# A change to a kernel

A Trainium2 kernel in raw Bass. Each change is traced through the code before it is run; then its result is given, and at the end why.

## The inputs

From the reference program:

~~~python
kernel_name = 'mk_adaln_attn_ffn_d1_seqx_r8_1b65b6'
~~~

The reference program's inputs, by name, type and shape:

~~~text
x: float32 [4, 256, 128]
cond_1024: float32 [4, 128]
L0_cond_w_q: float32 [128, 128]
L0_cond_b_q: float32 [128]
L0_cond_w_k: float32 [128, 128]
L0_cond_b_k: float32 [128]
L0_cond_w_v: float32 [128, 128]
L0_cond_b_v: float32 [128]
L0_cond_w_o: float32 [128, 128]
L0_cond_b_o: float32 [128]
L0_cond_w_f1: float32 [128, 512]
L0_cond_b_f1: float32 [512]
L0_cond_w_f2: float32 [512, 128]
L0_cond_b_f2: float32 [128]
L0_cond_w_ada: float32 [128, 768]
L0_cond_b_ada: float32 [768]
L0_attn_W_dq: float32 [128, 32]
L0_attn_W_uq: float32 [32, 128]
L0_attn_W_dkv: float32 [128, 32]
L0_attn_W_uk: float32 [32, 128]
L0_attn_W_uv: float32 [32, 128]
L0_attn_W_o: float32 [128, 128]
L0_cond2_Wx: float32 [128, 512]
L0_cond2_Wh: float32 [128, 512]
L0_cond2_b: float32 [512]
L0_ffn_w1: float32 [128, 512]
L0_ffn_b1: float32 [512]
L0_ffn_w2: float32 [512, 128]
L0_ffn_b2: float32 [128]
~~~

## The kernel

This version passes the check below. Parts that the changes do not touch are left out, as marked.

~~~python
import math
from contextlib import ExitStack
import concourse.bass as bass
from concourse import mybir
ALU = mybir.AluOpType
ACT = mybir.ActivationFunctionType
AX = mybir.AxisListType
F32 = mybir.dt.float32
F16 = mybir.dt.float16
BF16 = mybir.dt.bfloat16
B, S, D, H = 4, 256, 128, 16
HD = D // H
FF = 512
P = 128
HALVES = S // P
TILES = B * HALVES
GROUP = 4
NG = H // GROUP
FC = FF // P
VP = 32
HEAD_COLS = GROUP * (HD + 1)
LN_EXP = "natural_log_exp_and_others"
TANH_EXP = "exp_and_others"
EPS = 1e-7
MAX_TANH_ARG = 1.0 - 1e-5
CLIP = math.atanh(0.9999899864196777)
LN_EPS = 1e-6
TINY = EPS * EPS
SERIES_TO = 0.25
def _beta(a, b):
    return math.exp(math.lgamma(a) + math.lgamma(b) - math.lgamma(a + b))
HEADS_UP = _beta(HD / 2, 0.5) / _beta(D / 2, 0.5)
SCALE = 1.0 / math.sqrt(HD)
MASKED = -1e30
QK_SCALE = 1024.0
SLOTS = 4
# ... lines 37 to 39 left out
SMALL_COLS = 27
STEPS = 32
CHUNKS = S // STEPS
QB = STEPS
H_SCALE = 2.0
ROUNDER = 1.5 * 2.0 ** 13
SMALLEST = 1e-20
W_SCALE = 16.0
SLAB_POOL = H
SQUARES_TO_F2 = 8
A_SCALE = H_SCALE * W_SCALE
BF16_PARTS = 3
BIAS_ROWS = BF16_PARTS * 4
def adaln_attention_lstm_ffn(nc, x, cond, w_q, b_q, w_k, b_k, w_v, b_v, w_o, b_o, w_f1, b_f1, w_f2, b_f2,
                             w_ada, b_ada, W_dq, W_uq, W_dkv, W_uk, W_uv, W_o, Wx, Wh, b_g, w1, b1, w2, b2, out):
    with ExitStack() as ctx:
        def sb(name, shape, dt=F32):
            return ctx.enter_context(nc.sbuf_tensor(name, shape, dt))
        def ps(name, shape, dt=F32):
            return ctx.enter_context(nc.psum_tensor(name, shape, dt))
        def sem(name):
            return ctx.enter_context(nc.semaphore(name))
        ident = sb("ident", [P, P])
# ... lines 63 to 67 left out
        condT = sb("condT", [P, B])
# ... lines 69 to 79 left out
        wd = sb("wd", [P, 2, 32])
        wu = sb("wu", [64, 2, D])
        w_mla = sb("w_mla", [P, 3, D])
        wo_m = sb("wo_m", [P, D])
        wx = sb("wx", [P, 4, D])
        wh = sb("wh", [P, 4, D])
        bg = sb("bg", [1, 4, D])
        bg_rows = sb("bg_rows", [BIAS_ROWS, D], BF16)
        gate_cols = sb("gate_cols", [BIAS_ROWS, STEPS, 4, B], BF16)
        wox = sb("wox", [P, 4, D])
        wha = sb("wha", [P, 4, D], F16)
        whb = sb("whb", [P, 4, D], F16)
        whn = sb("whn", [P, 4, D], F16)
# ... lines 93 to 99 left out
        tb = sb("tb", [P, TILES, D])
# ... lines 101 to 104 left out
        q_tm = sb("q_tm", [P, 3, TILES, H, HD])
# ... lines 106 to 118 left out
        VD_FROM = H * B * S // 2 + B * S
# ... lines 120 to 131 left out
        mx8 = sb("mx8", [P, 2, 2 * GROUP])
        head_of = sb("head_of", [P, H])
        key_block = sb("key_block", [P, GROUP])
        gate_sel = sb("gate_sel", [BIAS_ROWS, 4])
        small = sb("small", [P, SMALL_COLS, TILES])
        st6 = sb("st6", [P, TILES, 6])
        mv = sb("mv", [P, TILES, 2])
        nq = sb("nq", [P, 3, 3 * TILES])
        hn_x = tb[:].rearrange("p t n -> p (t n)")[:, 0:3 * TILES * H]
        hn_t = tb[:].rearrange("p t n -> p (t n)")[:, 512:512 + 3 * TILES * H]
        mx = sb("mx", [P, 2, GROUP])
        pt_mla = q_sq[:].rearrange("p a t h d -> p (a t h d)")[:, 1024:2048].rearrange("p (a n) -> p a n", a=2)
        q_tm_flat = q_tm[:].rearrange("p a t h d -> p (a t h d)")
        wdT = q_tm_flat[0:64, 0:P]
        woT = q_tm_flat[:, P:2 * P]
        bg_parts = p_mla[0:1].rearrange("p a n -> p (a n)").bitcast(BF16)[:, 0:BIAS_ROWS * D].rearrange("p (r n) -> p r n", n=D)
        keep = sb("keep", [P, 2, B])
        emit = sb("emit", [P, 2, B])
        cell_f = sb("cell_f", [P, 2, B, 4])
        cell_a = sb("cell_a", [P, 2, B, 4])
        cell = sb("cell", [P, 2, B, 4])
        hid_f = sb("hid_f", [P, 2, B, 5])
        hid_a = sb("hid_a", [P, 2, B, 5])
        hid = sb("hid", [P, 2, B, 5], F16)
        h0 = sb("h0", [P, B])
        hist = v_tm[:].rearrange("p t n -> p (t n)").rearrange("p (t b) -> p t b", b=B)
        gel = ta[:].rearrange("p (a f) n -> p a f n", a=2)
        o_sb = tb[:, 0:2, :]
        xT = big[:, H * B * S // 2:H * B * S // 2 + B * S]
        oT = qT[:].rearrange("p t n -> p (t n)")
        bank = ps("bank", [P, 8, 512])
# ... lines 163 to 166 left out
        ld_mla = sem("ld_mla")
        ld_rnn = sem("ld_rnn")
# ... lines 169 to 171 left out
        selectors = sem("selectors")
        gate_cols_ready = sem("gate_cols_ready")
# ... lines 174 to 189 left out
        ada_ready = [sem("ada_msa_ready"), sem("ada_rest_ready")]
# ... lines 191 to 239 left out
        wd_turned = sem("wd_turned")
        wdT_ready = sem("wdT_ready")
        w_mla_mm = sem("w_mla_mm")
        w_mla_ready = sem("w_mla_ready")
# ... lines 244 to 268 left out
        wo_turned = sem("wo_turned")
        woT_ready = sem("woT_ready")
        wox_mm = sem("wox_mm")
        wox_ready = sem("wox_ready")
        x_turned = sem("x_turned")
        xT_ready = sem("xT_ready")
        w_ready = sem("w_ready")
# ... lines 276 to 295 left out
        def doubled(a):
            return a.unsqueeze(2).to_broadcast([P, TILES * H, 2, HD])
# ... lines 298 to 300 left out
        def row(a):
            return a.rearrange("(a n) -> a n", a=1)
        def spread(a, n=P):
            return row(a).partition_broadcast(n).rearrange("p a n -> p (a n)")
        def column(a, c):
            return a.rearrange("(c p) -> p c", c=c)
        def flat(a):
            return a.rearrange("p t n -> p (t n)")
        UNITS = [(0, 2 * i, None) for i in range(2)]
        UNITS += [(c, g, range(b, b + n)) for c in range(1, CHUNKS) for n in [B if c < GROUP else B // 2] for g in range(NG) for b in range(0, B, n)]
        FIRST_UNITS = 2
        SHADOW_UNITS = len(UNITS) - FIRST_UNITS
        def closes(m):
            return m == len(UNITS) - 1 or UNITS[m + 1][0] > UNITS[m][0]
        units_until = [sum(c <= k for c, _, _ in UNITS) for k in range(CHUNKS)]
        ADA_PARTS = ((0, 2 * D), (2 * D, 6 * D))
        REST_BANK = (6, 7, 0, 1)
        INPUT_STEPS = [*range(10, 16), *range(26, 31)]
        ZERO_STEPS = [7, 8]
        SHADOW_FROM = 3
        def unit_at(t, lag):
            m, w = divmod(t - SHADOW_FROM - lag, 3)
            return FIRST_UNITS + m if w == 0 and 0 <= m < SHADOW_UNITS else None
        FFN_FROM = 146
        FFN_EVERY = 14
        PIECES = [(c, 0, P) for c in range(CHUNKS - 1)] + [(CHUNKS - 1, 0, P - VP), (CHUNKS - 1, P - VP, P)]
        LAST = len(PIECES) - 1
        FFN_STEPS = [FFN_FROM + FFN_EVERY * c for c in range(CHUNKS - 1)] + [S - VP // B]
        ffn_of = {t0 + i: (p, i) for p, t0 in enumerate(FFN_STEPS) for i in range(min(FFN_EVERY, S - t0))}
        NO_PIECE = (LAST, S)
        UP_AT = ({i: range(i, i + 1) for i in range(FC)}, {i: range(2 * i, 2 * i + 2) for i in range(2)})
        GELU_AT = ({i + FC: range(i, i + 1) for i in range(FC)}, {2: range(FC)})
        DOWN_AT = ({i + 4: range(i, i + 1) for i in range(FC + 2)}, {2: range(0, 2), 3: range(2, 4), 4: range(4, 6)})
        RESULT_AT = (11, 7)
        def squeezed(p):
            return int(p == LAST - 1)
        def keep_bank(c):
            return bank[:, 3, (c % 4) * P:(c % 4 + 1) * P].rearrange("p (t b) -> p t b", b=B)
        def emit_bank(c):
            return bank[:, 5, (c % 4) * P:(c % 4 + 1) * P].rearrange("p (t b) -> p t b", b=B)
        def new_bank(c):
            return bank[:, 6 + c // 2 % 2, (c % 2) * 2 * P:(c % 2 + 1) * 2 * P].rearrange("p (t g b) -> p t g b", g=2, b=B)
        def up_bank(c):
            return bank[:, c % 2, :]
        def down_bank(c):
            return bank[:, 2, c % 2 * D:(c % 2 + 1) * D]
        def keys_of(m):
            return QB * (UNITS[m][0] + 1)
        PROJ = [("turn", 1, 0), ("turn", 1, 1), ("q", 1, 0), ("q", 1, 1), ("k", 1, 0), ("k", 1, 1),
                ("v", 1, 0), ("v", 1, 1)]
        PROJ_MM = {3 * i + 2: i for i in range(len(PROJ))}
        PROJ_COPY = {3 * i + 4: i for i in range(len(PROJ))}
# ... lines 353 to 358 left out
        def _(sp):
# ... lines 360 to 404 left out
            for c in range(1, CHUNKS):
# ... lines 406 to 411 left out
                for h in [r * GROUP + g for g in range(NG) for r in range(GROUP)]:
                    rows = slice(h * HD, (h + 1) * HD)
                    r, g = divmod(h, GROUP)
                    sp.dma_start(qz[rows, c % 2, :, g, QB * r:QB * r + QB], q_tokens[rows, c]).then_inc(qz_fill[c % 2][g], 16)
                if c in (1, GROUP):
                    f = c // GROUP
# ... lines 418 to 434 left out
        def _(pool):
            nc.gpsimd.memset(ident[:], 0.0).then_inc(consts, 1)
            nc.gpsimd.memset(mask[:], 0.0).then_inc(consts, 1)
            nc.gpsimd.memset(ones[:], 1.0).then_inc(consts, 1)
# ... lines 439 to 446 left out
            pool.wait_ge(consts, 4 + B)
            nc.gpsimd.tensor_copy(batch_of, ident[0:B, 0:B].unsqueeze(2).to_broadcast([B, B, P])).then_inc(batch_ready, 1)
            nc.gpsimd.tensor_copy(identb[:], ident[:]).then_inc(consts, 1)
            nc.gpsimd.tensor_copy(identh[:], ident[:]).then_inc(consts, 1)
            for h in range(SLAB_POOL):
                ins = nc.gpsimd.memset(slab_words[:, h, :], 0.0)
# ... lines 453 to 461 left out
            nc.gpsimd.memset(vm[:, :, :, HD:HD + 1], 1.0).then_inc(ones_ready, 1)
            pool.wait_ge(w_ready, 4)
            bias = bg[:].rearrange("a g n -> a (g n)")
            for i in range(BF16_PARTS):
# ... lines 466 to 468 left out
                if i < BF16_PARTS - 1:
                    nc.gpsimd.tensor_tensor(bias, bias, part, ALU.subtract).then_inc(bias_part, 1)
                    pool.wait_ge(bias_part, 2 * i + 2)
            pool.wait_ge(w_ready, 8)
            nc.gpsimd.tensor_tensor(whb[:], wh[:], wha[:], ALU.subtract).then_inc(w_ready, 1)
            pool.wait_ge(f1_mm, 1)
            for b in range(B):
# ... lines 476 to 479 left out
        def _(act):
# ... lines 481 to 483 left out
            def col(k):
                return small[:, k, :]
            def cols(k, n):
                return small[:, k:k + n, :]
            def root(a, y):
                taken[0] += 1
                act.wait_ge(roots_in, taken[0])
                nc.scalar.activation(y, a, ACT.Ln).then_inc(act_ch, 1)
                taken[1] += 1
                act.wait_ge(act_ch, taken[1])
                nc.scalar.activation(y, y, ACT.Exp, scale=-0.5).then_inc(roots_out, 1)
            def squared(src):
                for k in range(2):
                    taken[2] += 1
                    act.wait_ge(sq_in, taken[2])
                    ts = slice(TILES // 2 * k, TILES // 2 * (k + 1))
                    nc.scalar.activation(flat(tb[:, ts]), flat(src[:, ts]), ACT.Square).then_inc(sq_out, 1)
            def front_root(k):
                root(col(ARG), col(ROOT))
                act.wait_ge(ratio_ready, k)
                nc.scalar.activation(col(LN_PLUS), col(ARG), ACT.Ln, bias=1.0)
                nc.scalar.activation(col(LN_MINUS), col(ARG), ACT.Ln, bias=1.0, scale=-1.0).then_inc(ln_ready, 1)
            def join_roots(k, src):
                for i in range(2):
                    taken[2] += 1
                    act.wait_ge(sq_in, taken[2])
                    for t in range(B * i, B * i + B):
                        ins = nc.scalar.activation(a_sq[:, t], ta[:, t], ACT.Square, accum_out=small[:, A_SQ, t:t + 1])
                    ins.then_inc(sq_out, 1)
                    act.wait_ge(w_in, 2 * (k - 1) + i + 1)
                    nc.scalar.activation(flat(tb[:, B * i:B * i + B]), flat(v_tm[:, B * i:B * i + B]), ACT.Square).then_inc(w_sq_out, 1)
                root(cols(T_A, 2), cols(A_ROOT, 2))
                nc.scalar.preload_act_table_set(TANH_EXP)
                act.wait_ge(tanh_in, k)
                nc.scalar.activation(col(TANH_N), col(U_NORM), ACT.Tanh).then_inc(tanh_out, 1)
                act.wait_ge(x_weight_ready, k)
                for t in range(TILES):
                    nc.scalar.activation(tb[:, t], src[:, t], ACT.Copy, scale=small[:, X_WEIGHT, t:t + 1]).then_inc(x_part, 1)
            nc.scalar.preload_act_table_set(LN_EXP)
            act.wait_ge(consts, 4)
# ... lines 524 to 531 left out
            act.wait_ge(cond_t, 1)
            nc.scalar.activation(condT[:], bank[:, 0, 0:B], ACT.Copy).then_inc(cond_ready, 1)
            for k, (a, z) in enumerate(ADA_PARTS):
                act.wait_ge(ada_rows_mm, k + 1)
                nc.scalar.activation(ada_rows[:, a:z], bank[0:B, 5 + k, 0:z - a], ACT.Copy).then_inc(ada_rows_ready, 1)
            front_root(1)
            def ada_low(i):
                act.wait_ge(ada_mm, i + 1)
                nc.scalar.activation(ada[:, 2 * i:2 * i + 2, 0:2, :], bank[:, 1 + i, :].rearrange("p (b s d) -> p b s d", b=2, d=D), ACT.Copy).then_inc(ada_ready[0], 1)
            def ada_rest(b):
                act.wait_ge(ada_mm, 2 + b + 1)
                nc.scalar.activation(ada[:, b, 2:6, :], bank[:, REST_BANK[b], :].rearrange("p (s d) -> p s d", d=D), ACT.Copy).then_inc(ada_ready[1], 1)
            for i in range(2):
                ada_low(i)
            root(col(ARG), col(ROOT))
            for b in range(2):
                ada_rest(b)
            squared(v_tm)
            for k in range(2):
                act.wait_ge(v_turned, k + 1)
                nc.scalar.activation(vT[:, 4 * k:4 * k + 4, :].rearrange("p t n -> p (t n)"), bank[:, k, :], ACT.Copy).then_inc(vT_ready, 1)
            root(col(GUARDED), col(V_FACTOR))
            for t in range(TILES):
                act.wait_ge(qkv_ready, t + 1)
                nc.scalar.activation(q_sq[:, :, t].rearrange("p a h d -> p a (h d)"),
                                     q_tm[:, :, t].rearrange("p a h d -> p a (h d)"), ACT.Square).then_inc(squares, 1)
            root(hn_x, hn[:].rearrange("p a t h -> p (a t h)"))
            root(nq[:, 1, :], nq[:, 0, :])
            for b in range(2, B):
                ada_rest(b)
            act.wait_ge(qk_scaled, 1)
            nc.scalar.activation(q_pair[:, :, 0:2, :], doubled(qk_f[:, 0:TILES * H, :]), ACT.Copy).then_inc(q_high, 1)
            act.wait_ge(qk_scaled, 2)
            nc.scalar.activation(k_pair[:, :, 0:SLOTS:2, :], doubled(qk_f[:, TILES * H:2 * TILES * H, :]), ACT.Copy).then_inc(k_high, 1)
            for g in range(NG):
                act.wait_ge(q_turned, g + 1)
                nc.scalar.activation(qS[:, g, :], bank[:, NG + g, :].bitcast(F16), ACT.Copy).then_inc(qT_ready, 1)
            for w in range(2 * B * NG):
                act.wait_ge(score_mm, w + 1)
                if w >= 6:
                    act.wait_ge(pv_mm, w // 2 - 2)
                pair = w % 2
                nc.scalar.activation(p_cond[w % 6], bank[:, 2 * pair:2 * pair + 2, :].rearrange("p k n -> p (k n)"),
                                     ACT.Exp, scale=SCALE / QK_SCALE ** 2).then_inc(exp_done, 1)
            for k in range(2):
                act.wait_ge(oT_mm, k + 1)
                nc.scalar.activation(vT[:, 4 * k:4 * k + 4, :].rearrange("p t n -> p (t n)"), bank[:, 4 * (1 - k), :], ACT.Copy).then_inc(oT_ready, 1)
            join_roots(1, x_tm)
            act.wait_ge(wd_turned, 1)
            nc.scalar.activation(wdT[:], bank[0:64, 4, 0:P], ACT.Copy).then_inc(wdT_ready, 1)
            act.wait_ge(wo_turned, 1)
            nc.scalar.activation(woT, bank[:, 7, 0:P], ACT.Copy).then_inc(woT_ready, 1)
            act.wait_ge(w_mla_mm, 1)
            nc.scalar.activation(w_mla[:, 0, :], bank[:, 5, 0:D], ACT.Copy).then_inc(w_mla_ready, 1)
            nc.scalar.activation(w_mla[:, 1:3, :].rearrange("p a n -> p (a n)"), bank[:, 6, D:3 * D], ACT.Copy).then_inc(w_mla_ready, 1)
            for k in range(2):
                act.wait_ge(x_turned, k + 1)
                nc.scalar.activation(xT[:, 512 * k:512 * k + 512], bank[:, k, :], ACT.Copy).then_inc(xT_ready, 1)
            act.wait_ge(selectors, 3)
            nc.scalar.activation(gate_cols[:], gate_sel[:].unsqueeze(1).unsqueeze(3).to_broadcast([BIAS_ROWS, STEPS, 4, B]), ACT.Copy).then_inc(gate_cols_ready, 1)
            act.wait_ge(ld_rnn, 16 * 13)
            for w in (wx, bg):
                for g0, g1, f in ((0, 3, .5), (3, 4, 1.)):
                    nc.scalar.mul(w[:, g0:g1, :], w[:, g0:g1, :], A_SCALE * f).then_inc(w_ready, 1)
            for g0, g1, f in ((0, 3, .5), (3, 4, 1.)):
                nc.scalar.mul(wh[:, g0:g1, :], wh[:, g0:g1, :], W_SCALE * f).then_inc(w_ready, 1)
            act.wait_ge(w_ready, 6)
            nc.scalar.activation(wha[:].rearrange("p g n -> p (g n)"), wh[:].rearrange("p g n -> p (g n)"), ACT.Copy).then_inc(w_ready, 1)
            nc.scalar.mul(whn[:].rearrange("p g n -> p (g n)"), wh[:].rearrange("p g n -> p (g n)"), -1.0).then_inc(w_ready, 1)
            nc.scalar.mul(h0[:], condT[:], H_SCALE).then_inc(w_ready, 1)
            act.wait_ge(wox_mm, 1)
            nc.scalar.activation(wox[:].rearrange("p g n -> p (g n)"), bank[:, 7, :], ACT.Copy).then_inc(wox_ready, 1)
            nc.scalar.preload_act_table_set(LN_EXP)
            front_root(2)
            root(col(ARG), col(ROOT))
            squared(v_tm)
            root(col(GUARDED), col(V_FACTOR))
            for k in range(2):
                act.wait_ge(v_turned, 3 + k)
                nc.scalar.activation(vT[:, 4 * k:4 * k + 4, :].rearrange("p t n -> p (t n)"), bank[:, k, :], ACT.Copy).then_inc(vT_ready, 1)
            for t in range(TILES):
                act.wait_ge(f1_biased, t + 1)
                nc.scalar.activation(f1_sq[t % 2], f1_tm[t % 2], ACT.Square, accum_out=small[:, F1_FACTOR, t:t + 1]).then_inc(f1_norm, 1)
            root(col(GUARDED), col(F1_FACTOR))
            join_roots(2, x1_tm)
            act.wait_ge(co_turned, 1)
            nc.scalar.activation(flat(vT[:, 0:B]), bank[:, 0, :], ACT.Copy).then_inc(co_ready, 1)
            nc.scalar.activation(v_repeat, bank[:, 0, :].rearrange("p (b n) -> p b n", b=B)[:, :, 0:QB].unsqueeze(2).to_broadcast([P, B, GROUP, QB]),
                                 ACT.Copy).then_inc(co_repeated, 1)
            act.wait_ge(q_first_mm, 1)
            nc.scalar.mul(q_tokens[:, 0], bank[:, 2, 0:P].rearrange("p (b j) -> p b j", b=B), SCALE).then_inc(q_first_ready, 1)
            for h in [r * GROUP + g for g in (2, 3) for r in range(GROUP)]:
                nc.scalar.activation(kz[:, :, h % NG, h // NG], bank[:, 2, P:2 * P].rearrange("p (b k) -> p b k", b=B), ACT.Copy,
# ... lines 625 to 631 left out
            act.wait_ge(k_half_mm, 1)
            nc.scalar.activation(kT_tokens[:, :, 0:P], bank[:, 7, :].rearrange("p (b n) -> p b n", b=B), ACT.Copy).then_inc(k_half_ready, 1)
            def m_exp(m, part):
                keys, n = keys_of(m), len(UNITS[m][2]) // 2
                if part == 0:
                    act.wait_ge(mx_ready, m + 1)
                    act.wait_ge(mt_ready, m - 1)
                for j in range(n * part, n * (part + 1)):
                    ins = nc.scalar.activation(p_mla[:, m % 2, j * keys:(j + 1) * keys], bank[:, m % 2, j * keys:(j + 1) * keys],
                                               ACT.Exp, bias=mx[:, m % 2, j:j + 1])
                if part == 1:
                    ins.then_inc(mp_ready, 1)
            def v_half(k):
                act.wait_ge(v_half_mm, k + 1)
                nc.scalar.activation(vm[:, 2 * k:2 * k + 2, :, 0:HD], bank[:, 1, 2 * P * k:2 * P * (k + 1)].rearrange("p (t h d) -> p t h d", t=2, h=H),
                                     ACT.Copy).then_inc(v_half_ready, 1)
            def proj_copy(i):
                what, f, k = PROJ[i]
# ... lines 650 to 662 left out
            def gate_blank(c, i):
                nc.scalar.activation(bank[:, 3 + 2 * i, (c % 4) * P:(c % 4 + 1) * P], ident[:], ACT.Copy, scale=0.0).then_inc(gate_zero, 1)
            def gelu(p, fs=range(FC)):
                c, a, z = PIECES[p]
                if fs[0] == 0:
                    act.wait_ge(ff_mm, p + 1)
                    if 2 <= p < LAST:
                        act.wait_ge(y_mm, p - 1)
                for f in fs:
                    nc.scalar.activation(gel[:, c % 2, f, a:z], up_bank(c)[:, f * P + a:f * P + z], ACT.Gelu,
                                         scale=-1.0 / H_SCALE, bias=b1s[:, f:f + 1]).then_inc(gel_ready, 1)
            def act_jobs(t):
                if unit_at(t, 2) is not None:
# ... lines 676 to 687 left out
            for t in range(S):
# ... lines 689 to 692 left out
                act.wait_ge(keep_mm, t + 1)
                nc.scalar.activation(keep[:, k, :], keep_bank(c)[:, i], ACT.Tanh, scale=1.0 / A_SCALE).then_inc(keep_act, 1)
                act.wait_ge(emit_mm, t + 1)
                nc.scalar.activation(emit[:, k, :], emit_bank(c)[:, i], ACT.Tanh, scale=1.0 / A_SCALE).then_inc(emit_act, 1)
                act.wait_ge(new_mm, t + 1)
                nc.scalar.activation(cell_f[:, k, :, 1:3].rearrange("p b s -> p s b"), new_bank(c)[:, i], ACT.Tanh,
                                     scale=1.0 / A_SCALE).then_inc(new_act, 1)
                act.wait_ge(c_new, t + 2)
                nc.scalar.activation(hid_a[:, k, :, 0:4:3], cell[:, k, :, 3].unsqueeze(2).to_broadcast([P, B, 2]), ACT.Tanh,
# ... lines 702 to 706 left out
        def _(vec):
            counts = {}
            def go(ins, signal=None):
                s = dve if signal is None else signal
                ins.then_inc(s, 1)
                counts[id(s)] = counts.get(id(s), 0) + 1
                return s
            def done(s=dve):
                vec.wait_ge(s, counts[id(s)])
            def step(ins, signal=None):
                done(go(ins, signal))
            V = nc.vector
            def wide(a):
                return a.unsqueeze(2).to_broadcast([P, TILES, D])
            def statistics(src):
                for t in range(TILES):
                    go(V.bn_stats(st6[:, t, :], src[:, t, :]))
                done()
                for t in range(TILES):
                    go(V.bn_aggr(mv[:, t, :], st6[:, t, :]))
                done()
# ... lines 728 to 736 left out
            vec.wait_ge(consts, 4)
            V.tensor_reduce(head_of[:], ident[:].rearrange("p (h d) -> p h d", d=HD), AX.X, ALU.add).then_inc(selectors, 1)
            V.tensor_reduce(key_block[:], ident[:].rearrange("p (j k) -> p j k", k=QB), AX.X, ALU.add).then_inc(selectors, 1)
            V.tensor_reduce(gate_sel[:], ident[0:BIAS_ROWS, 0:BIAS_ROWS].rearrange("p (i g) -> p g i", g=4), AX.X, ALU.add).then_inc(selectors, 1)
            vec.wait_ge(ld_x, 32)
            statistics(x_tm)
            def col(k):
                return small[:, k, :]
            def cols(k, n):
                return small[:, k:k + n, :]
            def rsqrt(a, y, t, asked_since=0):
                vec.wait_ge(roots_out, counts[id(roots_in)] - asked_since)
                step(V.tensor_tensor(t, y, y, ALU.mult))
                step(V.scalar_tensor_tensor(t, t, -0.5, a, ALU.mult, ALU.mult))
                step(V.scalar_tensor_tensor(y, t, 1.5, y, ALU.add, ALU.mult))
            def half(a, k):
                n = a.shape[1] // 2
                return a[:, n * k:n * (k + 1)]
            def norms(dst):
                for k in range(2):
                    vec.wait_ge(sq_out, counts[id(sq_in)] - 1 + k)
                    go(V.tensor_reduce(half(dst, k), half(tb, k), AX.X, ALU.add))
                done()
# ... lines 760 to 762 left out
                def scaled(tiles):
                    for t in tiles:
                        go(V.scalar_tensor_tensor(ta[:, t, :], src[:, t, :], mv[:, t, 0:1], ada[:, t % B, part + 1, :], ALU.subtract, ALU.mult))
# ... lines 766 to 839 left out
            def head_sums(t):
                vec.wait_ge(squares, t + 1)
                go(V.tensor_reduce(hn[:, :, t, :], q_sq[:, :, t], AX.X, ALU.add))
# ... lines 843 to 876 left out
            def o_copy(u):
                vec.wait_ge(pv_mm, u + 1)
                if u >= 2:
                    vec.wait_ge(o_turned, u - 1)
                V.tensor_copy(oTs[:, u % 2, :], bank[:, 4 + u % 2, 0:S]).then_inc(o_copied, 1)
            def o_norm(u):
                vec.wait_ge(o_turned, u + 1)
                g, bb = divmod(u, B)
                tr = bank[:, 6 + u % 2, 0:HALVES * HEAD_COLS].rearrange("p (h j v) -> p h j v", h=HALVES, j=GROUP)
                step(V.reciprocal(rd[:, u % 2], tr[:, :, :, HD]))
                o4 = o_tm[:].rearrange("p t (g j d) -> p t g j d", g=NG, d=HD)
                V.tensor_tensor(o4[:, bb:TILES:B, g], tr[:, :, :, 0:HD],
                                rd[:, u % 2].unsqueeze(3).to_broadcast([P, HALVES, GROUP, HD]), ALU.mult).then_inc(o_normed, 1)
# ... lines 890 to 905 left out
            def f1_copy(t):
                vec.wait_ge(f1_turned, t + 1)
                if t >= 2:
                    vec.wait_ge(f2_tile, t - 1)
                V.tensor_copy(f1T[t % 2], bank[:, 4 + t % 2, :]).then_inc(f1T_ready, 1)
# ... lines 911 to 929 left out
            for g in range(NG // 2):
                V.tensor_tensor(kz[:, :, g], bank[:, 4, 0:P].rearrange("p (b k) -> p b k", b=B).unsqueeze(2).to_broadcast([P, B, GROUP, QB]),
                                head_of[:, g:H:NG].unsqueeze(1).unsqueeze(3).to_broadcast([P, B, GROUP, QB]), ALU.mult).then_inc(kz_low, 1)
            vec.wait_ge(vd_zero, 1)
            for b in range(B):
# ... lines 935 to 939 left out
            def m_first(m):
                vec.wait_ge(ms_mm, m + 1)
                s8 = bank[:, 1 - m, 0:2 * P].rearrange("p (j k) -> p j k", k=QB)
                step(V.tensor_reduce(mx8[:, m], s8, AX.X, ALU.max))
                V.tensor_tensor(p_mla[:, m, 0:2 * P].rearrange("p (j k) -> p j k", k=QB), s8,
                                mx8[:, m].unsqueeze(2).to_broadcast([P, 2 * GROUP, QB]), ALU.subtract).then_inc(mx_ready, 1)
            def m_max(m):
                keys, n = keys_of(m), len(UNITS[m][2])
                vec.wait_ge(ms_mm, m + 1)
                vec.wait_ge(mp_ready, m - 1)
                V.tensor_reduce(mx[:, m % 2, 0:n], bank[:, m % 2, 0:n * keys].rearrange("p (j n) -> p j n", n=keys), AX.X, ALU.max,
                                negate=True).then_inc(mx_ready, 1)
            def first_weights(m):
                cols = slice(2 * P * m, 2 * P * (m + 1))
                vec.wait_ge(mt_mm, m + 1)
                V.tensor_copy(pt_mla[:, m, 0:2 * P], bank[:, 2, cols]).then_inc(mt_ready, 1)
            def m_weights(m):
                n = len(UNITS[m][2]) * keys_of(m)
                vec.wait_ge(mp_ready, m + 1)
                vec.wait_ge(mpv_mm, m - 1)
                V.transpose(pt_mla[:, m % 2, 0:n], p_mla[:, m % 2, 0:n]).then_inc(mt_ready, 1)
            def m_norm(c):
                vec.wait_ge(mpv_mm, units_until[c])
                heads = bank[:, 4, 0:H * (HD + 1)].rearrange("p (g r v) -> p g r v", g=NG, r=GROUP)
                rdg = rdm[:].rearrange("p (g r) -> p g r", g=NG)
                step(V.reciprocal(rdg, heads[:, :, :, HD]))
                V.tensor_tensor(o_tm[:, c % 2, :].rearrange("p (r g d) -> p g r d", r=GROUP, g=NG), heads[:, :, :, 0:HD],
                                rdg.unsqueeze(3).to_broadcast([P, NG, GROUP, HD]), ALU.mult).then_inc(mo_normed, 1)
            def m_oT(c):
                vec.wait_ge(moT_mm, c + 1)
                V.tensor_copy(oT[:, c * P:(c + 1) * P].rearrange("p (t b) -> p t b", b=B),
                              bank[:, 2, 0:P].rearrange("p (b t) -> p t b", b=B)).then_inc(moT_ready, 1)
# ... lines 972 to 977 left out
            def result(p):
                c, a, z = PIECES[p]
                vec.wait_ge(y_mm, p + 1)
                vec.wait_ge(ld_xtb, 64)
                if 2 <= p < LAST:
                    vec.wait_ge(stored[c % 2], 16 * (c // 2))
                V.tensor_tensor(o_sb[a:z, c % 2, :], down_bank(c)[a:z], x_tb[a:z, c, :], ALU.add).then_inc(y_ready, 1)
# ... lines 985 to 1020 left out
        def _(pe):
            T = nc.tensor
            pe.wait_ge(consts, 4)
            pe.wait_ge(ld_ada, 48)
            T.transpose(bank[:, 0, 0:B], cond4[:], ident[0:B, 0:B]).then_inc(cond_t, 1)
            pe.wait_ge(cond_ready, 3)
            for k, (a, z) in enumerate(ADA_PARTS):
                T.matmul(bank[0:B, 5 + k, 0:z - a], ones[:, 0:B], ada_b[:, a:z], start=True, stop=False)
                T.matmul(bank[0:B, 5 + k, 0:z - a], condT[:], ada_w[:, a:z], start=False, stop=True).then_inc(ada_rows_mm, 1)
            pe.wait_ge(batch_ready, 1)
            def ada_rest(b):
                T.matmul(bank[:, REST_BANK[b], :], batch_of[:, b, :], ada_rows[:, 2 * D:6 * D], start=True, stop=True).then_inc(ada_mm, 1)
# ... lines 1033 to 1035 left out
                if b % 2:
                    ins.then_inc(ada_mm, 1)
            pe.wait_ge(ada_rows_ready, 2)
            for b in range(2):
                ada_rest(b)
            def turn8(src, base, signal, ready=None, count=0):
                for k in range(2):
                    if ready is not None:
                        pe.wait_ge(ready, count + k + 1)
                    for t in range(4):
                        ins = T.transpose(bank[:, base + k, t * P:(t + 1) * P], src(4 * k + t), ident[:])
                    ins.then_inc(signal, 1)
            turn8(lambda t: v_tm[:, t, :], 0, v_turned, sq_in)
            pe.wait_ge(ld_qkv, 96)
            for t in range(TILES):
                pe.wait_ge(vT_ready, 1 + t // 4)
                if t >= 4:
                    pe.wait_ge(qkv_ready, t - 3)
                T.matmul(bank[:, 2 + t % 4, 0:3 * D], vT[:, t, :], wqkv[:].rearrange("p a n -> p (a n)"), start=True, stop=True).then_inc(qkv_mm, 1)
            for b in range(2, B):
                ada_rest(b)
            pe.wait_ge(ada_ready[1], 4)
            pe.wait_ge(consts, 10)
            for pair, low, base, signal in ((q_pair, q_low, NG, q_turned), (k_pair, k_low, 0, k_turned)):
                pe.wait_ge(low, 1)
                stacks = pair.rearrange("p (t g j) s d -> p t g (j s d)", t=TILES, g=NG)
                for g in range(NG):
                    for t in range(TILES):
                        ins = T.transpose(bank[:, base + g, :].bitcast(F16)[:, t * P:(t + 1) * P], stacks[:, t, g], identh[:])
                    ins.then_inc(signal, 1)
            q_rows = q_slab.rearrange("p h (f n) -> p h f n", f=HALVES)
            def scores(w):
                u, pair = divmod(w, 2)
                g, bb = divmod(u, B)
                if w >= 2:
# ... lines 1071 to 1080 left out
            def values(u, kc):
                g, bb = divmod(u, B)
                if kc == 0:
                    pe.wait_ge(exp_done, 2 * u + 2)
                    if u >= 2:
                        pe.wait_ge(o_copied, u - 1)
                for j in range(GROUP):
                    ins = T.matmul(bank[VP * j:VP * j + VP, 4 + u % 2, 0:S], vaug[:, B * kc + bb, GROUP * g + j, :],
                                   p_cond[(2 * u + j // 2) % 6][:, (2 * kc + j % 2) * S:(2 * kc + j % 2 + 1) * S],
                                   start=(kc == 0), stop=(kc == 1), tile_position=(0, VP * j))
                if kc == 1:
                    ins.then_inc(pv_mm, 1)
            def o_turn(u):
                pe.wait_ge(o_copied, u + 1)
                if u >= 2:
                    pe.wait_ge(o_normed, u - 1)
                for half in range(HALVES):
                    ins = T.matmul(bank[:, 6 + u % 2, half * HEAD_COLS:(half + 1) * HEAD_COLS], oTs[:, u % 2, half * P:(half + 1) * P],
                                   ident[:].rearrange("p (j v) -> p j v", v=VP)[:, :, 0:HD + 1], start=True, stop=True)
                ins.then_inc(o_turned, 1)
            pe.wait_ge(kT_ready, 2)
            pe.wait_ge(vaug_ready, 1)
            N = 2 * B * NG
# ... lines 1104 to 1112 left out
            def o_project(k):
                pe.wait_ge(oT_ready, k + 1)
                for t in range(4 * k, 4 * k + 4):
                    ins = T.matmul(bank[:, 2 + k, (t % 4) * P:(t % 4 + 1) * P], vT[:, t, :], wo_c[:], start=True, stop=True)
                ins.then_inc(attn_mm, 1)
            def oT_half(k):
                pe.wait_ge(o_normed, B * NG)
                for t in range(4):
                    ins = T.transpose(bank[:, 4 * (1 - k), t * P:(t + 1) * P], o_tm[:, 4 * k + t, :], ident[:])
                ins.then_inc(oT_mm, 1)
            o_turn(B * NG - 1)
            pe.wait_ge(ld_cff, 16 * 6)
            oT_half(0)
            oT_half(1)
            o_project(0)
            o_project(1)
            pe.wait_ge(ld_mla, 16 * 6)
            T.transpose(bank[0:64, 4, 0:P], wd[:].rearrange("p a n -> p (a n)"), ident[:]).then_inc(wd_turned, 1)
            pe.wait_ge(wdT_ready, 1)
            for i, (rows, w) in enumerate(((slice(0, 32), wu[0:32, 0, :]), (slice(32, 64), wu[32:64, 0, :]), (slice(32, 64), wu[32:64, 1, :]))):
                ins = T.matmul(bank[:, 5 + min(i, 1), i * D:(i + 1) * D], wdT[rows, :], w, start=True, stop=True)
            ins.then_inc(w_mla_mm, 1)
            T.transpose(bank[:, 7, 0:P], wo_m[:], ident[:]).then_inc(wo_turned, 1)
            pe.wait_ge(ld_xtb, 64)
            turn8(lambda t: x_tb[:, t, :], 0, x_turned)
            pe.wait_ge(woT_ready, 1)
            pe.wait_ge(w_ready, 2)
            T.matmul(bank[:, 7, :], woT, wx[:].rearrange("p g n -> p (g n)"), start=True, stop=True).then_inc(wox_mm, 1)
            pe.wait_ge(xT_ready, 2)
            turn8(lambda t: v_tm[:, t, :], 0, v_turned, v_ready)
            pe.wait_ge(vT_ready, 4)
            def f1_product(t):
                if t >= 2:
                    pe.wait_ge(f1_biased, t - 1)
                T.matmul(bank[:, 2 + t % 2, :], vT[:, t, :], wf1[:], start=True, stop=True).then_inc(f1_mm, 1)
            def f1_turn(t):
                pe.wait_ge(f1_biased, t + 1)
                if t >= 2:
                    pe.wait_ge(f1T_ready, t - 1)
                for f in range(FC):
                    ins = T.transpose(bank[:, 4 + t % 2, f * P:(f + 1) * P], f1_tm[t % 2][:, f * P:(f + 1) * P], ident[:])
                ins.then_inc(f1_turned, 1)
            def f2_product(t):
                pe.wait_ge(f1T_ready, t + 1)
                for f in range(FC):
                    ins = T.matmul(bank[:, 6 + t // 4, (t % 4) * P:(t % 4 + 1) * P], f1T[t % 2][:, f * P:(f + 1) * P],
                                   wf2[:, f, :], start=(f == 0), stop=(f == FC - 1))
                ins.then_inc(f2_tile, 1)
            pe.wait_ge(wox_ready, 1)
            f1_product(0)
            for t in range(TILES):
                if t + 1 < TILES:
                    f1_product(t + 1)
                f1_turn(t)
                if t:
                    f2_product(t - 1)
            f2_product(TILES - 1)
            gate_outs = (emit_bank, lambda c: new_bank(c)[:, :, 0, :], keep_bank, lambda c: new_bank(c)[:, :, 1, :])
            def bias_of(c, gates):
                if gates == "keep":
                    T.matmul(keep_bank(c), bg_rows[:], gate_cols[:, :, 2, :], start=(c == 0), stop=True, skip_group_check=True)
                elif gates == "emit":
                    T.matmul(emit_bank(c), bg_rows[:], gate_cols[:, :, 0, :], start=(c == 0), stop=True, skip_group_check=True)
                else:
                    T.matmul(new_bank(c), bg_rows[:], gate_cols[:, :, 1:4:2, :], start=(c % 2 == 0), stop=True, skip_group_check=True)
            def input_of(c, gate):
                T.matmul(gate_outs[gate](c), wx[:, gate, :], xT[:, c * P:(c + 1) * P], start=False, stop=True, skip_group_check=True)
            def attended_of(c, gate):
                return T.matmul(gate_outs[gate](c), wox[:, gate, :], oT[:, c * P:(c + 1) * P], start=False, stop=True, skip_group_check=True)
            def inputs_of(c, i):
                if i < 3:
                    bias_of(c, ("keep", "emit", "new")[i])
                elif i < 7:
                    input_of(c, i - 3)
                else:
                    if i == 7:
                        pe.wait_ge(moT_ready, c + 1)
                    attended_of(c, i - 7)
            pe.wait_ge(sq_in, SQUARES_TO_F2)
            pe.wait_ge(bias_ready, 16)
            pe.wait_ge(gate_cols_ready, 1)
            pe.wait_ge(w_ready, 10)
            for gates, which in (("new", (1, 3)), ("keep", (2,)), ("emit", (0,))):
                bias_of(0, gates)
# ... lines 1197 to 1203 left out
            pe.wait_ge(co_ready, 1)
            pe.wait_ge(w_mla_ready, 2)
            first = vT[:, 0:B, 0:QB]
            T.matmul(bank[:, 4, 0:P], w_mla[:, 1, :], first, start=True, stop=True).then_inc(k_first_mm, 1)
            T.matmul(bank[:, 2, P:2 * P], w_mla[:, 1, :], first, start=True, stop=True)
            T.matmul(bank[:, 2, 0:P], w_mla[:, 0, :], first, start=True, stop=True).then_inc(q_first_mm, 1)
            pe.wait_ge(co_repeated, 1)
            for b in range(B):
# ... lines 1212 to 1226 left out
            def first_turn(m):
                pe.wait_ge(mp_ready, m + 1)
                if m:
                    pe.wait_ge(mt_ready, m)
                for i in range(2):
                    ins = T.transpose(bank[:, 2, (2 * m + i) * P:(2 * m + i + 1) * P], p_mla[:, m, i * P:(i + 1) * P], ident[:])
                ins.then_inc(mt_mm, 1)
            def first_values(m):
                pe.wait_ge(mt_ready, m + 1)
                for i in range(2):
                    g = 2 * m + i
                    for b in range(B):
                        q = slice(QB * b, QB * b + QB)
                        n = GROUP * (HD + 1)
                        ins = T.matmul(bank[q, 4, n * g:n * (g + 1)], pt_mla[:, m, i * P + QB * b:i * P + QB * (b + 1)], vd[:, b, 0, :, g, :],
                                       start=True, stop=True, tile_position=(0, QB * b))
                ins.then_inc(mpv_mm, 1)
            def m_turn_out(c):
                pe.wait_ge(mo_normed, c + 1)
                T.transpose(bank[:, 2, 0:P], o_tm[:, c % 2, :], ident[:]).then_inc(moT_mm, 1)
            pe.wait_ge(q_first_ready, 1)
            pe.wait_ge(consts, 10)
            for m in range(FIRST_UNITS):
                first_scores(m)
            T.matmul(bank[:, 4, 0:3 * P], w_mla[:, 0, :], vT[:, 0:B, QB:P], start=True, stop=True).then_inc(q_half_mm, 1)
            first_turn(0)
            pe.wait_ge(vd_ready, 2 * B)
            T.matmul(bank[:, 7, :], w_mla[:, 1, :], flat(vT[:, 0:B]), start=True, stop=True).then_inc(k_half_mm, 1)
            first_turn(1)
            pe.wait_ge(q_half_ready, 1)
            def v_half(k):
                for t in (2 * k, 2 * k + 1):
                    ins = T.matmul(bank[:, 1, t * P:(t + 1) * P], vT[:, t, :], w_mla[:, 2, :], start=True, stop=True)
                ins.then_inc(v_half_mm, 1)
# ... lines 1261 to 1375 left out
                def add(gates):
                    for gate in gates:
                        acc = gate_outs[gate](c)[:, i]
                        T.matmul(acc, wha[:, gate, :], hid[:, k, :, 2], start=False, stop=True, skip_group_check=True)
                        T.matmul(acc, whb[:, gate, :], hid[:, k, :, 2], start=False, stop=True, skip_group_check=True)
                        ins = T.matmul(acc, whn[:, gate, :], hid[:, k, :, 4], start=False, stop=True, skip_group_check=True)
                    return ins
# ... lines 1383 to 1394 left out
_INS = ['x', 'cond_1024', 'L0_cond_w_q', 'L0_cond_b_q', 'L0_cond_w_k', 'L0_cond_b_k', 'L0_cond_w_v', 'L0_cond_b_v',
# ... lines 1396 to 1398 left out
def kernel(**inputs):
# ... lines 1400 to 1404 left out
    for name in _INS:
        a = np.ascontiguousarray(inputs[name])
        arrays[f"in_{name}"] = a
        args.append(nc.dram_tensor(f"in_{name}", a.shape, mybir.dt.from_np(a.dtype), kind="ExternalInput").ap())
    args.append(nc.dram_tensor("out_y", (B, S, D), F32, kind="ExternalOutput").ap())
# ... lines 1410 to 1413 left out
~~~

## The check

Each version is built for the chip and then run in the instruction-level simulator with its race detector on. The run must end, and the outputs must be finite and agree with the reference within bounds. A version can fail by a data race, a semaphore race, a deadlock, NaN or inf, wrong values, a read of memory that it has not written, or a refusal by the build. The simulator fills memory that was never written with NaN and refuses most reads of bytes that still belong to an earlier tile. The race detector takes semaphore waits and drains, with what follows from them, as order. Queue order serves between TensorE's matmuls and transposes, except in the row-tile case below; on another engine it does not order a compute instruction's write after an earlier compute instruction's read, whatever the distance. It also counts as data races, when nothing orders them, two engines on one PSUM bank and 32-partition quadrant, reads included; two matmuls from different row tiles of one tiling mode into one bank and quadrant; and two Pool instructions in which different Q7 cores both read or both write the same 16 partitions, the cores being counted from each operand's start partition. A wait on an engine's compute instruction covers its earlier compute instructions. Most reads of SBUF or PSUM bytes last written under another tensor's name are refused, padding included.

## Change 1, to the kernel above

~~~diff
--- before.py
+++ after.py
@@ -141,9 +141,8 @@
         hn_t = tb[:].rearrange("p t n -> p (t n)")[:, 512:512 + 3 * TILES * H]
         mx = sb("mx", [P, 2, GROUP])
         pt_mla = q_sq[:].rearrange("p a t h d -> p (a t h d)")[:, 1024:2048].rearrange("p (a n) -> p a n", a=2)
-        q_tm_flat = q_tm[:].rearrange("p a t h d -> p (a t h d)")
-        wdT = q_tm_flat[0:64, 0:P]
-        woT = q_tm_flat[:, P:2 * P]
+        wdT = tb[:].rearrange("p t n -> p (t n)")[0:64, 3 * TILES * H:3 * TILES * H + P]
+        woT = tb[:].rearrange("p t n -> p (t n)")[:, 512 + 3 * TILES * H:512 + 3 * TILES * H + P]
         bg_parts = p_mla[0:1].rearrange("p a n -> p (a n)").bitcast(BF16)[:, 0:BIAS_ROWS * D].rearrange("p (r n) -> p r n", n=D)
         keep = sb("keep", [P, 2, B])
         emit = sb("emit", [P, 2, B])
@@ -555,14 +554,39 @@
                 act.wait_ge(qkv_ready, t + 1)
                 nc.scalar.activation(q_sq[:, :, t].rearrange("p a h d -> p a (h d)"),
                                      q_tm[:, :, t].rearrange("p a h d -> p a (h d)"), ACT.Square).then_inc(squares, 1)
+                if t == 1:
+                    act.wait_ge(wd_turned, 1)
+                    nc.scalar.activation(wdT, bank[0:64, 6, 0:P], ACT.Copy).then_inc(wdT_ready, 1)
+                if t == 2:
+                    act.wait_ge(wo_turned, 1)
+                    nc.scalar.activation(woT, bank[:, 6, P:2 * P], ACT.Copy).then_inc(woT_ready, 1)
+                if t == 5:
+                    act.wait_ge(w_mla_mm, 1)
+                    nc.scalar.activation(w_mla[:, 0, :], bank[:, 6, 2 * P:3 * P], ACT.Copy).then_inc(w_mla_ready, 1)
+                if t == 6:
+                    nc.scalar.activation(w_mla[:, 1:3, :].rearrange("p a n -> p (a n)"), bank[:, 7, 0:2 * P], ACT.Copy).then_inc(w_mla_ready, 1)
+            act.wait_ge(selectors, 3)
+            nc.scalar.activation(gate_cols[:], gate_sel[:].unsqueeze(1).unsqueeze(3).to_broadcast([BIAS_ROWS, STEPS, 4, B]), ACT.Copy).then_inc(gate_cols_ready, 1)
             root(hn_x, hn[:].rearrange("p a t h -> p (a t h)"))
             root(nq[:, 1, :], nq[:, 0, :])
             for b in range(2, B):
                 ada_rest(b)
+            act.wait_ge(ld_rnn, 16 * 13)
+            for w in (wx, bg):
+                for g0, g1, f in ((0, 3, .5), (3, 4, 1.)):
+                    nc.scalar.mul(w[:, g0:g1, :], w[:, g0:g1, :], A_SCALE * f).then_inc(w_ready, 1)
+            for g0, g1, f in ((0, 3, .5), (3, 4, 1.)):
+                nc.scalar.mul(wh[:, g0:g1, :], wh[:, g0:g1, :], W_SCALE * f).then_inc(w_ready, 1)
+            act.wait_ge(w_ready, 6)
+            nc.scalar.activation(wha[:].rearrange("p g n -> p (g n)"), wh[:].rearrange("p g n -> p (g n)"), ACT.Copy).then_inc(w_ready, 1)
+            nc.scalar.mul(whn[:].rearrange("p g n -> p (g n)"), wh[:].rearrange("p g n -> p (g n)"), -1.0).then_inc(w_ready, 1)
+            nc.scalar.mul(h0[:], condT[:], H_SCALE).then_inc(w_ready, 1)
             act.wait_ge(qk_scaled, 1)
             nc.scalar.activation(q_pair[:, :, 0:2, :], doubled(qk_f[:, 0:TILES * H, :]), ACT.Copy).then_inc(q_high, 1)
             act.wait_ge(qk_scaled, 2)
             nc.scalar.activation(k_pair[:, :, 0:SLOTS:2, :], doubled(qk_f[:, TILES * H:2 * TILES * H, :]), ACT.Copy).then_inc(k_high, 1)
+            act.wait_ge(wox_mm, 1)
+            nc.scalar.activation(wox[:].rearrange("p g n -> p (g n)"), bank[:, 7, :], ACT.Copy).then_inc(wox_ready, 1)
             for g in range(NG):
                 act.wait_ge(q_turned, g + 1)
                 nc.scalar.activation(qS[:, g, :], bank[:, NG + g, :].bitcast(F16), ACT.Copy).then_inc(qT_ready, 1)
@@ -577,30 +601,9 @@
                 act.wait_ge(oT_mm, k + 1)
                 nc.scalar.activation(vT[:, 4 * k:4 * k + 4, :].rearrange("p t n -> p (t n)"), bank[:, 4 * (1 - k), :], ACT.Copy).then_inc(oT_ready, 1)
             join_roots(1, x_tm)
-            act.wait_ge(wd_turned, 1)
-            nc.scalar.activation(wdT[:], bank[0:64, 4, 0:P], ACT.Copy).then_inc(wdT_ready, 1)
-            act.wait_ge(wo_turned, 1)
-            nc.scalar.activation(woT, bank[:, 7, 0:P], ACT.Copy).then_inc(woT_ready, 1)
-            act.wait_ge(w_mla_mm, 1)
-            nc.scalar.activation(w_mla[:, 0, :], bank[:, 5, 0:D], ACT.Copy).then_inc(w_mla_ready, 1)
-            nc.scalar.activation(w_mla[:, 1:3, :].rearrange("p a n -> p (a n)"), bank[:, 6, D:3 * D], ACT.Copy).then_inc(w_mla_ready, 1)
             for k in range(2):
                 act.wait_ge(x_turned, k + 1)
                 nc.scalar.activation(xT[:, 512 * k:512 * k + 512], bank[:, k, :], ACT.Copy).then_inc(xT_ready, 1)
-            act.wait_ge(selectors, 3)
-            nc.scalar.activation(gate_cols[:], gate_sel[:].unsqueeze(1).unsqueeze(3).to_broadcast([BIAS_ROWS, STEPS, 4, B]), ACT.Copy).then_inc(gate_cols_ready, 1)
-            act.wait_ge(ld_rnn, 16 * 13)
-            for w in (wx, bg):
-                for g0, g1, f in ((0, 3, .5), (3, 4, 1.)):
-                    nc.scalar.mul(w[:, g0:g1, :], w[:, g0:g1, :], A_SCALE * f).then_inc(w_ready, 1)
-            for g0, g1, f in ((0, 3, .5), (3, 4, 1.)):
-                nc.scalar.mul(wh[:, g0:g1, :], wh[:, g0:g1, :], W_SCALE * f).then_inc(w_ready, 1)
-            act.wait_ge(w_ready, 6)
-            nc.scalar.activation(wha[:].rearrange("p g n -> p (g n)"), wh[:].rearrange("p g n -> p (g n)"), ACT.Copy).then_inc(w_ready, 1)
-            nc.scalar.mul(whn[:].rearrange("p g n -> p (g n)"), wh[:].rearrange("p g n -> p (g n)"), -1.0).then_inc(w_ready, 1)
-            nc.scalar.mul(h0[:], condT[:], H_SCALE).then_inc(w_ready, 1)
-            act.wait_ge(wox_mm, 1)
-            nc.scalar.activation(wox[:].rearrange("p g n -> p (g n)"), bank[:, 7, :], ACT.Copy).then_inc(wox_ready, 1)
             nc.scalar.preload_act_table_set(LN_EXP)
             front_root(2)
             root(col(ARG), col(ROOT))
@@ -1045,6 +1048,10 @@
                     for t in range(4):
                         ins = T.transpose(bank[:, base + k, t * P:(t + 1) * P], src(4 * k + t), ident[:])
                     ins.then_inc(signal, 1)
+            pe.wait_ge(ada_ready[1], 2)
+            pe.wait_ge(ld_mla, 16 * 6)
+            T.transpose(bank[0:64, 6, 0:P], wd[:].rearrange("p a n -> p (a n)"), ident[:]).then_inc(wd_turned, 1)
+            T.transpose(bank[:, 6, P:2 * P], wo_m[:], ident[:]).then_inc(wo_turned, 1)
             turn8(lambda t: v_tm[:, t, :], 0, v_turned, sq_in)
             pe.wait_ge(ld_qkv, 96)
             for t in range(TILES):
@@ -1052,9 +1059,18 @@
                 if t >= 4:
                     pe.wait_ge(qkv_ready, t - 3)
                 T.matmul(bank[:, 2 + t % 4, 0:3 * D], vT[:, t, :], wqkv[:].rearrange("p a n -> p (a n)"), start=True, stop=True).then_inc(qkv_mm, 1)
+            pe.wait_ge(wdT_ready, 1)
+            pe.wait_ge(woT_ready, 1)
+            for i, (rows, w) in enumerate(((slice(0, 32), wu[0:32, 0, :]), (slice(32, 64), wu[32:64, 0, :]), (slice(32, 64), wu[32:64, 1, :]))):
+                ins = T.matmul(bank[:, 6 + min(i, 1), (2 * P, 0, P)[i]:(3 * P, P, 2 * P)[i]], wdT[rows, :], w, start=True, stop=True)
+            ins.then_inc(w_mla_mm, 1)
             for b in range(2, B):
                 ada_rest(b)
+            pe.wait_ge(w_ready, 2)
+            pe.wait_ge(w_mla_ready, 2)
+            T.matmul(bank[:, 7, :], woT, wx[:].rearrange("p g n -> p (g n)"), start=True, stop=True).then_inc(wox_mm, 1)
             pe.wait_ge(ada_ready[1], 4)
+            pe.wait_ge(wox_ready, 1)
             pe.wait_ge(consts, 10)
             for pair, low, base, signal in ((q_pair, q_low, NG, q_turned), (k_pair, k_low, 0, k_turned)):
                 pe.wait_ge(low, 1)
@@ -1126,18 +1142,8 @@
             oT_half(1)
             o_project(0)
             o_project(1)
-            pe.wait_ge(ld_mla, 16 * 6)
-            T.transpose(bank[0:64, 4, 0:P], wd[:].rearrange("p a n -> p (a n)"), ident[:]).then_inc(wd_turned, 1)
-            pe.wait_ge(wdT_ready, 1)
-            for i, (rows, w) in enumerate(((slice(0, 32), wu[0:32, 0, :]), (slice(32, 64), wu[32:64, 0, :]), (slice(32, 64), wu[32:64, 1, :]))):
-                ins = T.matmul(bank[:, 5 + min(i, 1), i * D:(i + 1) * D], wdT[rows, :], w, start=True, stop=True)
-            ins.then_inc(w_mla_mm, 1)
-            T.transpose(bank[:, 7, 0:P], wo_m[:], ident[:]).then_inc(wo_turned, 1)
             pe.wait_ge(ld_xtb, 64)
             turn8(lambda t: x_tb[:, t, :], 0, x_turned)
-            pe.wait_ge(woT_ready, 1)
-            pe.wait_ge(w_ready, 2)
-            T.matmul(bank[:, 7, :], woT, wx[:].rearrange("p g n -> p (g n)"), start=True, stop=True).then_inc(wox_mm, 1)
             pe.wait_ge(xT_ready, 2)
             turn8(lambda t: v_tm[:, t, :], 0, v_turned, v_ready)
             pe.wait_ge(vT_ready, 4)
@@ -1158,7 +1164,6 @@
                     ins = T.matmul(bank[:, 6 + t // 4, (t % 4) * P:(t % 4 + 1) * P], f1T[t % 2][:, f * P:(f + 1) * P],
                                    wf2[:, f, :], start=(f == 0), stop=(f == FC - 1))
                 ins.then_inc(f2_tile, 1)
-            pe.wait_ge(wox_ready, 1)
             f1_product(0)
             for t in range(TILES):
                 if t + 1 < TILES:
~~~

### Trace

1. Hunks in the diff's order.
   - Views: `wdT` and `woT` leave `q_tm` for `tb` columns.
   - ACT squares loop: adds the `wdT`, `woT`, `w_mla` copies at t = 1, 2, 5, 6, then `gate_cols`.
   - ACT after `ada_rest(2..3)`: the `ld_rnn` wait and the `wx`, `bg`, `wh`, `wha`, `whn`, `h0` work. After `k_high`: the `wox` copy.
   - ACT after `join_roots(1, x_tm)`: the same blocks removed.
   - PE before the first `turn8`: waits, then `wd` and `wo_m` transposes into bank 6.
   - PE after the qkv loop: weight products in banks 6 and 7, then the `wox` product in bank 7, and a `wox_ready` wait before the q turns.
   - PE after attention: old blocks and the old `wox_ready` wait removed.

2. Columns of `tb`: 3 * 8 * 16 = 384. `hn_x` is 0:384, `wdT` 384:512 on partitions 0:64, `hn_t` 512:896, `woT` 896:1024. The tensor has 8 * 128 = 1024 columns, so all fit and none overlap. The name is `tb` for both writer and reader.

3. Does ACT overwrite `tb` while Vector still reads the squares? `squared(v_tm)` fills all of `tb`, and `norms` reduces it and ends in `done()`. ACT then passes `root(col(GUARDED), col(V_FACTOR))`, whose argument follows from those norms and is announced on `roots_in`. The `wdT` copy comes later on ACT. The Vector reads are therefore over, as far as the printed helper shows; `front` is partly left out.

4. Who next writes those columns after PE reads `woT`? ACT's own next full write is in `join_roots(1, x_tm)`, after `act.wait_ge(wox_mm, 1)`. That wait covers the earlier `wdT` products too. The other printed use in between is ACT's read of `hn_x`; `hn_x` and `hn_t` are disjoint by step 2. Vector's lines 843 to 876 are left out.

5. Bank 6 on entry. `ada_rest(0)` and `ada_rest(1)` write banks 6 and 7. PE waits `ada_ready[1]` >= 2, and ACT's second increment follows `ada_mm` >= 4 and the read of bank 7. Both writes and both reads are complete before the `wd` transpose. The `ada_rows` product in bank 6 is older and was waited on by `ada_rows_ready` 2.

6. Does ACT read bank 6 for `wdT` while PE still turns `wo_m` into the same bank? `wd_turned` alone would allow it. But ACT has earlier passed `act.wait_ge(v_turned, k + 1)` for k = 1, signalled by a PE transpose issued after both weight transposes. A wait on a PE instruction covers its earlier ones, and the Trainium skill states that matmuls complete in program order. No conflict in bank 6.

7. PE then writes bank 6 at columns 256:384. `pe.wait_ge(wdT_ready, 1)` and `pe.wait_ge(woT_ready, 1)` put both ACT reads before it. Trips:
   - i = 0: rows 0:32, bank 6, 256:384.
   - i = 1: rows 32:64, bank 7, 0:128.
   - i = 2: rows 32:64, bank 7, 128:256.
   
   The two row tiles use different banks. `ada_rest(1)`, another low-row product in bank 7, finished by step 5. The Trainium skill says `first_mm` clears bits rather than data, and nothing here accumulates, so the two starts in bank 7 leave each other's values alone.

8. Do the copies take the right columns? ACT at t = 5 reads bank 6 256:384 into `w_mla[:, 0]`; at t = 6 it reads bank 7 0:256 into `w_mla[:, 1:3]`. These match the three products. `w_mla_mm` rides on i = 2 and covers i = 0. Shapes are [64, 128], [128, 128] and [128, 256].

9. Can the squares loop lock up? At t = 1 and t = 2 the turns are already issued. At t = 5 ACT waits for products after all eight qkv matmuls; the last, t = 7, needs `qkv_ready` >= 4. ACT has by then squared tiles 0 to 5, so even `head_sums(4)` is fed. PE also needs `wdT_ready` and `woT_ready`, given at t = 1 and 2. It moves.

10. The second stretch: PE issues `ada_rest(2)` and `ada_rest(3)`, then waits `w_ready` 2 and `w_mla_ready` 2. ACT passes its `ada_rest` copies on those products, scales `wx` (counts 1, 2), `bg` (3, 4), `wh` (5, 6), then `wha` 7, `whn` 8, `h0` 9. PE's `wox` product overwrites bank 7 only after `w_mla_ready` 2, so after ACT's read at t = 6. Right operands: `woT`, scaled `wx`.

11. PE waits `wox_ready` before q turns into banks 4 to 7, so bank 7 is read out first. ACT reaches the `wox` copy after `qk_scaled` 2 and `k_high`; `qk_scaled` comes from Vector before any turn is needed, in the printed flow. No cycle is visible there.

12. `w_ready` has Pool as a second incrementer. Pool waits for 8 before its own, so thresholds 2, 4, 6 and 8 are met by ACT alone, and 10 needs all. No ambiguous wait arises.

13. `w_ready` 4 is now reached before attention rather than after it, so `bg_parts` in `p_mla` may be filled earlier. Could that overlap another use? `p_mla`'s declaration and the split lines are left out. If it lies in `q_sq`, beside `pt_mla`, the head sums that read those bytes precede `root(hn_x, ...)`. Printed uses under the name `p_mla` come in the later attention, after PE waited `bias_ready`. A share with `p_cond` cannot be excluded.

14. The earlier waits on `ld_mla` 96 and `ld_rnn` 208 depend on where those loads are issued; the SP lines 360 to 404 are left out. The destinations `wd`, `wu`, `wo_m`, `wx`, `wh`, `bg` are tensors of their own, so no printed dependency ties these six to attention.

15. Removed waits after attention. `turn8` of `x_tb` writes banks 0 and 1. Bank 0 held the second `oT_half`, read before `oT_ready` 2, which `o_project(1)` waits for. Bank 1 held scores; `values` waited `exp_done` 32. The slab under `xT` was last read by those scores, so `x_turned` still covers it. `f1_product` follows `vT_ready` 4, hence the later front.

16. Activation tables: the moved work is Copy and multiply, which the Trainium skill lists as filler in every set (copy) or plain arithmetic of that engine; the `LN_EXP` preload before `front_root(2)` remains.

17. Nothing printed fails. The riskiest new access is `wdT`/`woT` in `tb`, closed by `roots_in` before and `wox_mm` after. The remaining exposure is Pool's possibly earlier write to `p_mla` and the issue place of the `ld_rnn` loads. The forecast is a pass.

Verdict before the run: it passes the check (chance of passing: 69 in 100).

### Result

The version passed the check.

## Why change 1 passed

A near version deadlocked:

~~~text
DeadlockException: Deadlock detected!
simulate(): machine quiescent with 29 timeline(s) still parked — deadlock:
  core 0 I-115: parked on SemWait { wait: SyncWait { sync_type: semaphore, id: 207, ant_name: Some("q_half_ready"), wait_mode: sem_ge_imm, wait_value: Some(1), wait_reg: None }, receive_overhead_ns: 0 }
  core 0 I-3517: parked on SemWait { wait: SyncWait { sync_type: semaphore, id: 179, ant_name: Some("f1_mm"), wait_mode: sem_ge_imm, wait_value: Some(1), wait_reg: None }, receive_overhead_ns: 7 }
[cut]
~~~

From that version to this one:

~~~diff
--- before.py
+++ after.py
@@ -602,4 +602,7 @@
                 nc.scalar.activation(vT[:, 4 * k:4 * k + 4, :].rearrange("p t n -> p (t n)"), bank[:, 4 * (1 - k), :], ACT.Copy).then_inc(oT_ready, 1)
             join_roots(1, x_tm)
+            for k in range(2):
+                act.wait_ge(x_turned, k + 1)
+                nc.scalar.activation(xT[:, 512 * k:512 * k + 512], bank[:, k, :], ACT.Copy).then_inc(xT_ready, 1)
             nc.scalar.preload_act_table_set(LN_EXP)
             front_root(2)
~~~

The most easily broken place is the ACT stretch after `join_roots(1, x_tm)`. Change 1 takes the `wdT`, `woT`, `w_mla`, `gate_cols`, weight-scaling and `wox` blocks away on both sides of the `xT` loop and must leave that loop. PE issues `turn8(lambda t: x_tb[:, t, :], 0, x_turned)` and then stops at `pe.wait_ge(xT_ready, 2)`. The only printed increments of `xT_ready` are the two trips of `nc.scalar.activation(xT[:, 512 * k:512 * k + 512], ...).then_inc(xT_ready, 1)`: 0 + 1 + 1 = 2.

The near version lacks these copies, which are the only lines that differ. The count stays at 0, and PE cannot reach `f1_product(0)`, whose matmul increments `f1_mm`. The message shows an instruction parked on `f1_mm` at 1, the count that `pool.wait_ge(f1_mm, 1)` waits for too. The other, on `q_half_ready`, is likely a downstream waiter whose line is left out; PE's own wait on it lies beyond the block. The printed part of the message does not name the `xT_ready` wait itself.

The deciding rule comes from the code: a wait needs enough increments that do not themselves depend on it. The moved work holds separately: `ada_ready[1]`, `v_turned`, `wdT_ready`, `woT_ready`, `w_mla_ready` and `wox_ready` order its hand-overs in banks 6 and 7.

The trace in hindsight. The forecast was right. Steps 5 to 11 decided it: bank hand-overs, matched product columns, and a moving squares loop. Their counts hold on recounting: `ada_mm` 4, `qkv_ready` 4 at t = 7, `w_ready` 9 from ACT plus 1 from Pool. There is a gap: step 15 went through the region of removed blocks but never paired `pe.wait_ge(xT_ready, 2)` with the two kept copies, the place the near version broke. Step 13's "If it lies in `q_sq`" was a guess about a left-out declaration; step 14 rested on left-out SP lines, steps 3, 4 and 11 partly on left-out Vector lines, and step 15 partly on `scores`. The pass settles those doubts for the simulator; a chip run is not run.

To carry over. When blocks around a kept loop are moved to an earlier point, count the remaining increments of every semaphore that the other engine still waits on there, the kept loop's own included.
